# A change to a kernel

A Trainium2 kernel in raw Bass. Each change is traced through the code before it is run; then its result is given, and at the end why.

## The inputs

From the reference program:

~~~python
kernel_name = 'mk_cond_resid_d2_seqx_r8_1b612b'
_drawn_inputs = setup_inputs
def setup_inputs(seed: int=0):
    np.random.seed(seed)
    _w = jnp.asarray
    def _rec_inputs():
        import jax
        import jax.numpy as jnp
        _rk = jax.random.key(seed)
        x = -0.000125 + 0.9999 * jax.random.normal(jax.random.fold_in(_rk, 1), (64, 32, 512), jnp.float32)
        _lenS = 32 - jax.random.randint(jax.random.fold_in(_rk, 7), (64,), 0, max(1, 32 // 4) + 1, jnp.int32)
        _lenS2 = 32 - jax.random.randint(jax.random.fold_in(_rk, 8), (64,), 0, max(1, 32 // 4) + 1, jnp.int32)
        condB_codebook = -0.0625 + 0.715345 * jax.random.normal(jax.random.fold_in(_rk, 11), (64,), jnp.float32)
        itok_B_0_15 = jax.random.randint(jax.random.fold_in(_rk, 12), (64,), 0, 16, jnp.int32)
        return (x, condB_codebook, itok_B_0_15)
    x, condB_codebook, itok_B_0_15 = _rec_inputs()
    def _L0_cond_setup():
        import jax, jax.numpy as jnp
        import numpy as np
        GROUP = 128
        LORA_ALPHA = 32.0
        LORA_RANK = 64
        key = jax.random.key(seed)
        k1, k2, k3, k4 = jax.random.split(key, 4)
        O, I = (512, 512)
        x = jax.random.normal(k1, (4, 256, I), dtype=jnp.float32)
        weight = jax.random.normal(k2, (O, I), dtype=jnp.float32) * 0.02
        wg = weight.reshape(O, I // GROUP, GROUP)
        scale_log = jnp.log(jnp.clip(jnp.max(jnp.abs(wg), axis=2, keepdims=True), 1e-05))
        codebook = jnp.array([-1.0, -0.25, 0.0, 1.0], dtype=jnp.float32)
        lora_A = jax.random.normal(k3, (LORA_RANK, I), dtype=jnp.float32) * 0.02
        lora_B = jax.random.normal(k4, (O, LORA_RANK), dtype=jnp.float32) * 0.02
        return {'x': x, 'weight': weight, 'scale_log': scale_log, 'codebook': codebook, 'lora_A': lora_A, 'lora_B': lora_B}
    _L0_cond_all = _L0_cond_setup()
    _L0_cond_in = {k: v for k, v in _L0_cond_all.items() if k in ('weight', 'scale_log', 'lora_A', 'lora_B')}
    del _L0_cond_all
    def _L1_cond_setup():
        import jax, jax.numpy as jnp
        import numpy as np
        B, C, T = (64, 32, 512)
        S, D = (16, 32)
        key = jax.random.key(seed)
        k1, k2, k3 = jax.random.split(key, 3)
        x = jax.random.normal(k1, (B, C, T), dtype=jnp.float32)
        condition = jax.random.randint(k2, (B,), 0, S, dtype=jnp.int64)
        bound = float(np.sqrt(6.0 / C))
        weights = jax.random.uniform(k3, (S, C, D), dtype=jnp.float32, minval=-bound, maxval=bound)
        return {'x': x, 'condition': condition, 'weights': weights}
    _L1_cond_all = _L1_cond_setup()
    _L1_cond_in = {k: v for k, v in _L1_cond_all.items() if k in ('weights',)}
    del _L1_cond_all
    return {'x': x, 'condB_codebook': condB_codebook, 'itok_B_0_15': itok_B_0_15, 'L0_cond_weight': _L0_cond_in['weight'], 'L0_cond_scale_log': _L0_cond_in['scale_log'], 'L0_cond_lora_A': _L0_cond_in['lora_A'], 'L0_cond_lora_B': _L0_cond_in['lora_B'], 'L1_cond_weights': _L1_cond_in['weights']}
def setup_inputs(seed=0):
    import zlib
    import numpy as np
    out = dict(_drawn_inputs(seed))
    spreads = {}
    factors = {}
    for name, (base, spread) in spreads.items():
        noise = np.random.default_rng([zlib.crc32(name.encode()), seed]).standard_normal(out[name].shape)
        drawn = base * np.exp(spread * noise) if base else spread * noise
        out[name] = jnp.asarray(drawn.astype(out[name].dtype))
    for name, factor in factors.items():
        out[name] = (out[name] * factor).astype(out[name].dtype)
    return out
~~~

## The kernel

This version passes the check below.

~~~python
from contextlib import ExitStack
import concourse.bass as bass
from concourse import mybir
ALU = mybir.AluOpType
ACT = mybir.ActivationFunctionType
F32 = mybir.dt.float32
F32R = mybir.dt.float32r
I32 = mybir.dt.int32
AX_X = mybir.AxisListType.X
P = 128
BIG = 1.5e38
SLOTS = 8
LORA_SCALE = 32.0 / 64.0
LOG2E = 1.4426950408889634
LN2_HI = 0.693359375
LN2_LO = -2.12194440e-4
ROUND = 1.5 * 2.0 ** 23 + 127.0
EXP_COEFFS = [1 / 5040.0, 1 / 720.0, 1 / 120.0, 1 / 24.0, 1 / 6.0, 0.5, 1.0]
def build(nc, x, codebook, tokens, weight, scale_log, lora_a, lora_b, experts, out):
    B, C, T = x.shape
    O, I = weight.shape
    R = lora_a.shape[0]
    L = codebook.shape[0]
    G = scale_log.shape[1]
    NE = experts.shape[0]
    PB = P // C
    RT = B * C // P
    OC = O // P
    IC = I // P
    HALVES = 2
    HO = O // HALVES
    UH = OC // HALVES
    NB_OUT = 3
    STORES = ((4, 4, 4, 4), (4, 4, 4, 2, 1, 1))
    LT = 2
    SHARED_SLOT = SLOTS - 1
    POOL_ADD_AT = (9,11,13)
    POOL_SLOTS = (4, 3)
    PE_UNITS = 1
    KEEP_WARM = (8,0)
    WARM_UP = 10
    Z_FIRST = (15,0,1)
    EARLY = sum(Z_FIRST)
    LATE_HIGH = 11
    TURN_AT = (12,13)
    assert G == IC and T == I and L == 64
    x_rows = x.rearrange("b c t -> (b c) t").rearrange("(r p) t -> p r t", p=P)
    out_rows = out.rearrange("b c t -> (b c) t").rearrange("(r p) t -> p r t", p=P)
    picked_dram = nc.dram_tensor("picked_dram", (B, C * C), F32, kind="Internal").ap()
    with ExitStack() as ctx:
        def sb(name, shape, dt=F32):
            return ctx.enter_context(nc.sbuf_tensor(name, shape, dt))
        def bank(name, shape):
            return ctx.enter_context(nc.psum_tensor(name, shape, F32))
        def sem(name):
            return ctx.enter_context(nc.semaphore(name))
        x_sb = sb("x_sb", [P, RT, T])
        w_sb = sb("w_sb", [P, OC, I])
        la_sb = sb("la_sb", [R, I])
        lb_sb = sb("lb_sb", [P, OC, R])
        slog = sb("slog", [P, OC, G])
        cb_raw = sb("cb_raw", [P, L])
        tok_sb = sb("tok_sb", [B, 1], I32)
        picked = sb("picked", [B, C * C])
        blocks = sb("blocks", [P, RT, P])
        ident = sb("ident", [P, P])
        cb = sb("cb", [P, L])
        half_cb = sb("half_cb", [P, L])
        cbmax = sb("cbmax", [P, 2])
        tree = sb("tree", [P, L + 1])
        used = sb("used", [P, L])
        unused = sb("unused", [P, L])
        level = sb("level", [P, L])
        held = sb("held", [P, L + 1])
        step = sb("step", [P, L])
        step_up = sb("step_up", [P, L])
        key = sb("key", [P, L])
        match = sb("match", [P, SLOTS, L])
        junk = sb("junk", [P, L])
        top = sb("top", [P, SLOTS])
        top_step = sb("top_step", [P, SLOTS])
        base = sb("base", [P, 1])
        count = sb("count", [P, 1])
        count_i = sb("count_i", [P, 1], I32)
        warm_sb = sb("warm_sb", [P, 1])
        NSC = OC * G
        e_x = sb("e_x", [P, NSC])
        e_t = sb("e_t", [P, NSC])
        e_k = sb("e_k", [P, NSC])
        e_r = sb("e_r", [P, NSC])
        e_2k = sb("e_2k", [P, NSC])
        e_p = sb("e_p", [P, 2, NSC])
        scale = sb("scale", [P, OC, G])
        rscale = sb("rscale", [P, OC, G])
        scale_diag = sb("scale_diag", [P, PE_UNITS, G, P])
        lora_sb = sb("lora_sb", [P, I])
        HI = UH * I
        lbt = sb("lbt", [R, O])
        norm = sb("norm", [P, HI])
        jump = sb("jump", [P, SLOTS, HI])
        acc = sb("acc", [P, HI])
        diff = acc
        quant = w_sb
        m_hi = sb("m_hi", [P, IC, O], F32R)
        m_lo = sb("m_lo", [P, IC, O], F32R)
        z_hi = sb("z_hi", [P, RT, IC, P], F32R)
        z_lo = sb("z_lo", [P, RT, IC, P], F32R)
        z_sb = x_sb
        out_sb = x_sb
        delta_ps = bank("delta_ps", [P, UH, I])
        turn_ps = bank("turn_ps", [P, IC, P])
        z_ps = [bank(f"z_ps{i}", [P, IC, P]) for i in range(2)]
        out_ps = bank("out_ps", [P, NB_OUT, 512])
        out_bank = [out_ps[:, k].rearrange("p (i n) -> p i n", i=IC) for k in range(NB_OUT)]
        turn_bank = [turn_ps[:], out_bank[2], turn_ps[:], z_ps[0][:]]
        early_z = [z_ps[0][:], z_ps[1][:], out_bank[0], out_bank[1]]
        def pool_adds(h, s):
            return h * POOL_SLOTS[0] + s - 1
        def z_bank_no(r):
            return r % (4 if r < EARLY else 2)
        lora_in = sem("lora_in")
        slog_in = sem("slog_in")
        cb_in = sem("cb_in")
        tok_in = sem("tok_in")
        w_in = [sem(f"w_in{u}") for u in range(OC)]
        XD = RT // LT
        x_in = [sem(f"x_in{i}") for i in range(XD)]
        picked_in = sem("picked_in")
        gather_started = sem("gather_started")
        blocks_clear = sem("blocks_clear")
        picked_ready = sem("picked_ready")
        pool_step = sem("pool_step")
        ident_ready = sem("ident_ready")
        blocks_ready = sem("blocks_ready")
        lbt_turned = sem("lbt_turned")
        lbt_ready = sem("lbt_ready")
        delta_ready = sem("delta_ready")
        delta_used = sem("delta_used")
        lora_saved = sem("lora_saved")
        picked_out = sem("picked_out")
        scale_ready = sem("scale_ready")
        scale_diag_ready = sem("scale_diag_ready")
        top_matched = sem("top_matched")
        top_step_picked = sem("top_step_picked")
        jump_ready = sem("jump_ready")
        pool_sum_ready = sem("pool_sum_ready")
        quant_ready = sem("quant_ready")
        warm = sem("warm")
        z_copied = sem("z_copied")
        turned = sem("turned")
        m_hi_ready = sem("m_hi_ready")
        m_lo_ready = sem("m_lo_ready")
        z_ready = sem("z_ready")
        z_hi_ready = sem("z_hi_ready")
        z_lo_ready = sem("z_lo_ready")
        out_ready = sem("out_ready")
        out_copied = sem("out_copied")
        stored = sem("stored")
        dve_step = sem("dve_step")
        search_step = sem("search_step")
        block = ctx.enter_context(nc.Block())
        @block.sync
        def _(sp):
            sp.dma_start(tok_sb[:], tokens.rearrange("(b o) -> b o", o=1)).then_inc(tok_in, 16)
            sp.dma_start(slog[:], scale_log.rearrange("(u p) g one -> p u (g one)", p=P)).then_inc(slog_in, 16)
            sp.dma_start(lb_sb[:], lora_b.rearrange("(u p) r -> p u r", p=P)).then_inc(lora_in, 16)
            sp.dma_start(la_sb[:], lora_a).then_inc(lora_in, 16)
            def load_w(u):
                sp.dma_start(w_sb[:, u], weight[u * P:(u + 1) * P]).then_inc(w_in[u], 16)
            def load_x(i):
                rows = slice(i * LT, (i + 1) * LT)
                sp.dma_start(x_sb[:, rows], x_rows[:, rows]).then_inc(x_in[i], 16)
            sp.wait_ge(gather_started, 1)
            load_w(0)
            load_w(1)
            sp.wait_ge(picked_ready, 1)
            sp.dma_start(picked_dram, picked[:]).then_inc(picked_out, 16)
            load_x(0)
            sp.wait_ge(picked_out, 16)
            sp.wait_ge(blocks_clear, 1)
            for q in range(PB):
                sp.dma_start(blocks[q * C:(q + 1) * C, :, q * C:(q + 1) * C],
                             picked_dram.rearrange("(r q) (c d) -> q c r d", q=PB, c=C)[q]
                             ).then_inc(blocks_ready, 16)
            for i in range(1, XD):
                load_x(i)
                if i == XD // 2:
                    load_w(2)
                    load_w(3)
            sent = 0
            for h in range(HALVES):
                r = 0
                for k in STORES[h]:
                    sent += 1
                    sp.wait_ge(out_copied, h * RT + r + k)
                    sp.dma_start(out_rows[:, r:r + k, h * HO:(h + 1) * HO],
                                 out_sb[:, r:r + k, h * HO:(h + 1) * HO]).then_inc(stored, 16)
                    r += k
            sp.wait_ge(stored, 16 * sent)
        @block.gpsimd
        def _(pool):
            nc.gpsimd.memset(ident[:], 0.0).then_inc(pool_step, 1)
            pool.wait_ge(pool_step, 1)
            nc.gpsimd.affine_select(out=ident[:], in_=ident[:], compare_op=ALU.not_equal, fill=1.0, base=0,
                                    pattern=[[-1, P]], channel_multiplier=1).then_inc(ident_ready, 1)
            pool.wait_ge(tok_in, 16)
            nc.gpsimd.indirect_dma_start(picked[:], None, experts.rearrange("e c d -> e (c d)"),
                                         bass.IndirectOffsetOnAxis(ap=tok_sb[:, 0:1], axis=0),
                                         engine_sem=gather_started).then_inc(picked_in, 16)
            nc.gpsimd.memset(blocks[:], 0.0).then_inc(blocks_clear, 1)
            pool.wait_ge(picked_in, 16)
            diagonal = picked[:, 0:C * C:C + 1]
            nc.gpsimd.tensor_scalar(diagonal, diagonal, 1.0, None, ALU.add).then_inc(picked_ready, 1)
            pool.wait_ge(top_matched, 1)
            nc.gpsimd.tensor_tensor(match[:], match[:],
                                    step_up[:].rearrange("p (o l) -> p o l", o=1).broadcast_to([P, SLOTS, L]),
                                    ALU.mult).then_inc(top_step_picked, 1)
            def add_step(h, s):
                pool.wait_ge(jump_ready, h * (POOL_SLOTS[0] + 1) + s + 1)
                if s > 1:
                    pool.wait_ge(pool_sum_ready, pool_adds(h, s))
                place, cols = (s, slice(0, HI)) if s < POOL_SLOTS[h] else (SHARED_SLOT, slice(I, HI))
                nc.gpsimd.tensor_tensor(jump[:, 0, cols], jump[:, 0, cols], jump[:, place, cols], ALU.add
                                        ).then_inc(pool_sum_ready, 1)
            for s in range(1, POOL_SLOTS[0] + 1):
                add_step(0, s)
            for r in range(RT):
                pool.wait_ge(z_copied, r + 1)
                if r >= LATE_HIGH:
                    pool.wait_ge(z_hi_ready, r + 1)
                flat = z_hi[:, r].rearrange("p i n -> p (i n)")
                nc.gpsimd.tensor_tensor(z_lo[:, r].rearrange("p i n -> p (i n)"), z_sb[:, r],
                                        flat.bitcast(F32), ALU.subtract).then_inc(z_lo_ready, 1)
                if r in POOL_ADD_AT:
                    add_step(1, POOL_ADD_AT.index(r) + 1)
        @block.scalar
        def _(act):
            act.dma_start(cb_raw[:], codebook.rearrange("(o l) -> o l", o=1).broadcast_to([P, L])
                          ).then_inc(cb_in, 16)
            act.wait_ge(ident_ready, 1)
            nc.scalar.activation(warm_sb[:], ident[:, 0:1], ACT.Copy).then_inc(warm, 1)
            act.wait_ge(lbt_turned, 1)
            nc.scalar.activation(lbt[:], turn_ps[0:R].rearrange("p a b -> p (a b)"), ACT.Copy,
                                 scale=LORA_SCALE).then_inc(lbt_ready, 1)
            act.wait_ge(scale_ready, 1)
            for u in range(PE_UNITS):
                for g in range(G):
                    nc.scalar.activation(scale_diag[:, u, g], ident[:], ACT.Copy,
                                         scale=scale[:, u, g:g + 1]).then_inc(scale_diag_ready, 1)
            act.wait_ge(delta_ready, UH)
            act.wait_ge(delta_used, 1)
            nc.scalar.activation(lora_sb[:], delta_ps[:, 1], ACT.Copy).then_inc(lora_saved, 1)
            def high_z(r):
                act.wait_ge(z_ready, r + 1)
                bank = early_z[z_bank_no(r)]
                if r < LATE_HIGH:
                    nc.scalar.activation(z_hi[:, r], bank, ACT.Copy).then_inc(z_hi_ready, 1)
                nc.scalar.activation(z_sb[:, r], bank.rearrange("p i n -> p (i n)"), ACT.Copy
                                     ).then_inc(z_copied, 1)
            def late_high(r):
                act.wait_ge(z_copied, r + 1)
                nc.scalar.activation(z_hi[:, r].rearrange("p i n -> p (i n)"), z_sb[:, r], ACT.Copy
                                     ).then_inc(z_hi_ready, 1)
            def high_m(u):
                act.wait_ge(turned, u + 1)
                nc.scalar.activation(m_hi[:, :, u * P:(u + 1) * P], turn_bank[u], ACT.Copy).then_inc(m_hi_ready, 1)
            def copy_out(n):
                h, r = n // RT, n % RT
                act.wait_ge(out_ready, n + 1)
                nc.scalar.activation(out_sb[:, r, h * HO:(h + 1) * HO], out_ps[:, n % NB_OUT, 0:HO],
                                     ACT.Copy).then_inc(out_copied, 1)
            for u in range(UH):
                for r in range(sum(Z_FIRST[:u]), sum(Z_FIRST[:u + 1])):
                    high_z(r)
                high_m(u)
            for r in range(sum(Z_FIRST[:UH]), EARLY):
                high_z(r)
            for r in range(RT):
                if r + EARLY < RT:
                    high_z(r + EARLY)
                copy_out(r)
                if r + LATE_HIGH < RT:
                    late_high(r + LATE_HIGH)
                if r == TURN_AT[0]:
                    high_m(2)
                if r == TURN_AT[1]:
                    high_m(3)
            for n in range(RT, 2 * RT):
                copy_out(n)
        @block.tensor
        def _(pe):
            pe.wait_ge(ident_ready, 1)
            for _ in range(WARM_UP):
                nc.tensor.matmul(delta_ps[:, 0, 0:P], ident[:], ident[:], start=True, stop=True)
            pe.wait_ge(lora_in, 32)
            for u in range(OC):
                last = nc.tensor.transpose(turn_ps[0:R, u, :], lb_sb[:, u, :], ident[:])
            last.then_inc(lbt_turned, 1)
            def delta(u):
                if u == 0:
                    pe.wait_ge(lbt_ready, 1)
                if u == UH:
                    pe.wait_ge(delta_used, 1)
                if u == UH + 1:
                    pe.wait_ge(lora_saved, 1)
                nc.tensor.matmul(delta_ps[:, u % UH], lbt[:, u * P:(u + 1) * P], la_sb[:], start=True,
                                 stop=True).then_inc(delta_ready, 1)
            def make_z(r):
                pe.wait_ge(x_in[r // (RT // XD)], 16)
                if r == 0:
                    pe.wait_ge(blocks_ready, 16 * PB)
                before = [t for t in range(r) if z_bank_no(t) == z_bank_no(r)]
                if before:
                    pe.wait_ge(z_copied, before[-1] + 1)
                for i in range(IC):
                    last = nc.tensor.matmul(early_z[z_bank_no(r)][:, i, :], x_sb[:, r, i * P:(i + 1) * P], blocks[:, r, :],
                                            start=True, stop=True)
                last.then_inc(z_ready, 1)
            def turn(u):
                pe.wait_ge(quant_ready, u + 1)
                if u == 0:
                    pe.wait_ge(scale_diag_ready, PE_UNITS * G)
                if u == 2:
                    pe.wait_ge(m_lo_ready, 1)
                if u == 3:
                    pe.wait_ge(z_copied, RT)
                own = slice(u * P, (u + 1) * P)
                for i in range(IC):
                    chunk = slice(i * P, (i + 1) * P)
                    if u >= PE_UNITS:
                        last = nc.tensor.transpose(turn_bank[u][:, i, :], quant[:, u, chunk], ident[:])
                        continue
                    nc.tensor.matmul(turn_bank[u][:, i, :], quant[:, u, chunk], scale_diag[:, u, i], start=True, stop=False)
                    if i == u:
                        nc.tensor.matmul(turn_bank[u][:, i, :], ident[:], ident[:], start=False, stop=False)
                    last = nc.tensor.matmul(turn_bank[u][:, i, :], la_sb[:, chunk], lbt[:, own], start=False, stop=True)
                last.then_inc(turned, 1)
            def product(n):
                h, r = n // RT, n % RT
                if r == 0:
                    pe.wait_ge(m_hi_ready, (h + 1) * UH)
                    pe.wait_ge(m_lo_ready, (h + 1) * UH)
                if h == 0:
                    pe.wait_ge(z_hi_ready, r + 1)
                    pe.wait_ge(z_lo_ready, r + 1)
                    before = [t for t in range(EARLY) if z_bank_no(t) == 2 + n]
                    if before:
                        pe.wait_ge(z_copied, before[-1] + 1)
                if n >= NB_OUT:
                    pe.wait_ge(out_copied, n - NB_OUT + 1)
                dst = out_ps[:, n % NB_OUT, 0:HO]
                cols = slice(h * HO, (h + 1) * HO)
                k = 0
                for i in range(IC):
                    for zz, mm in ((z_lo, m_hi), (z_hi, m_lo), (z_hi, m_hi)):
                        last = nc.tensor.matmul(dst, zz[:, r, i, :], mm[:, i, cols], start=(k == 0),
                                                stop=(k == 3 * IC - 1))
                        k += 1
                last.then_inc(out_ready, 1)
            delta(0)
            delta(1)
            for _ in range(KEEP_WARM[0]):
                nc.tensor.matmul(out_ps[:, 2, 0:P], ident[:], ident[:], start=True, stop=True)
            delta(2)
            delta(3)
            for _ in range(KEEP_WARM[1]):
                nc.tensor.matmul(out_ps[:, 2, 0:P], ident[:], ident[:], start=True, stop=True)
            make_z(0)
            for r in range(1, Z_FIRST[0]):
                make_z(r)
            turn(0)
            for r in range(Z_FIRST[0], sum(Z_FIRST[:2])):
                make_z(r)
            turn(1)
            for r in range(sum(Z_FIRST[:UH]), EARLY):
                make_z(r)
            for r in range(RT):
                if r + EARLY < RT:
                    make_z(r + EARLY)
                product(r)
                if r == TURN_AT[0]:
                    turn(2)
                if r == TURN_AT[1]:
                    turn(3)
            for n in range(RT, 2 * RT):
                product(n)
        @block.vector
        def _(dve):
            done = [0]
            def run(ins):
                done[0] += 1
                ins.then_inc(dve_step, 1)
                return done[0]
            def need(n):
                dve.wait_ge(dve_step, n)
            V = nc.vector
            dve.wait_ge(slog_in, 16)
            s_in = slog[:].rearrange("p u g -> p (u g)")
            a = run(V.tensor_scalar(e_x[:], s_in, -87.0, 88.0, ALU.max, ALU.min))
            dve.wait_ge(cb_in, 16)
            b = run(V.tensor_reduce(cbmax[:, 0:1], cb_raw[:], AX_X, ALU.max, apply_absolute_value=True))
            need(a)
            a = run(V.tensor_scalar(e_t[:], e_x[:], LOG2E, ROUND, ALU.mult, ALU.add))
            need(b)
            b = run(V.tensor_scalar(cbmax[:, 1:2], cbmax[:, 0:1], 1e-8, None, ALU.max))
            need(a)
            a = run(V.tensor_scalar(e_k[:], e_t[:], ROUND, None, ALU.subtract))
            need(b)
            b = run(V.reciprocal(cbmax[:, 0:1], cbmax[:, 1:2]))
            need(a)
            a = run(V.scalar_tensor_tensor(e_r[:], e_k[:], -LN2_HI, e_x[:], ALU.mult, ALU.add))
            need(b)
            b = run(V.tensor_scalar(cb[:], cb_raw[:], cbmax[:, 0:1], None, ALU.mult))
            need(a)
            a = run(V.scalar_tensor_tensor(e_r[:], e_k[:], -LN2_LO, e_r[:], ALU.mult, ALU.add))
            need(b)
            b = run(V.tensor_scalar(half_cb[:], cb[:], 0.5, None, ALU.mult))
            run(V.tensor_scalar(e_2k[:].bitcast(I32), e_t[:].bitcast(I32), 23, None, ALU.logical_shift_left))
            run(V.memset(tree[:, 0:1], -BIG))
            run(V.memset(tree[:, L:L + 1], BIG))
            run(V.memset(held[:, 0:1], 0.0))
            need(b)
            b = run(V.tensor_tensor(tree[:, 1:L], half_cb[:, 0:L - 1], half_cb[:, 1:L], ALU.add))
            need(a)
            a = run(V.tensor_scalar(e_p[:, 0], e_r[:], EXP_COEFFS[0], None, ALU.mult))
            n_exp = 1
            s = L // 4
            while s >= 1:
                nodes, low, high = tree[:, s:L:2 * s], tree[:, 0:L:2 * s], tree[:, 2 * s:L + 1:2 * s]
                need(b)
                b = run(V.tensor_tensor(nodes, nodes, low, ALU.max))
                need(a)
                a = run(V.scalar_tensor_tensor(e_p[:, n_exp % 2], e_p[:, (n_exp - 1) % 2], EXP_COEFFS[n_exp],
                                               e_r[:], ALU.add, ALU.mult))
                n_exp += 1
                need(b)
                b = run(V.tensor_tensor(nodes, nodes, high, ALU.min))
                s //= 2
            while n_exp < len(EXP_COEFFS):
                need(a)
                a = run(V.scalar_tensor_tensor(e_p[:, n_exp % 2], e_p[:, (n_exp - 1) % 2], EXP_COEFFS[n_exp],
                                               e_r[:], ALU.add, ALU.mult))
                n_exp += 1
            need(b)
            b = run(V.tensor_tensor(used[:], tree[:, 0:L], tree[:, 1:L + 1], ALU.is_lt))
            need(a)
            scale_flat = scale[:].rearrange("p u g -> p (u g)")
            a = run(V.scalar_tensor_tensor(scale_flat, e_p[:, (n_exp - 1) % 2], 1.0, e_2k[:], ALU.add, ALU.mult))
            need(b)
            b = run(V.tensor_scalar(unused[:], used[:], -1.0, 1.0, ALU.mult, ALU.add))
            b2 = run(V.tensor_tensor(level[:], used[:], cb[:], ALU.mult))
            k1 = run(V.tensor_scalar(key[:], used[:], 2 * BIG, -BIG, ALU.mult, ALU.add))
            need(a)
            a = run(V.reciprocal(rscale[:].rearrange("p u g -> p (u g)"), scale_flat))
            dve.sem_inc(scale_ready, 1)
            need(b2)
            b = run(V.tensor_tensor_scan(held[:, 1:L + 1], unused[:], level[:], 0.0, ALU.mult, ALU.add))
            need(k1)
            k1 = run(V.tensor_tensor(key[:], key[:], tree[:, 0:L], ALU.min))
            need(b)
            b = run(V.tensor_tensor(step[:], held[:, 1:L + 1], held[:, 0:L], ALU.subtract))
            need(k1)
            k1 = run(V.max(top[:], key[:]))
            need(b)
            b = run(V.scalar_tensor_tensor(step_up[:], tree[:, 0:L], -BIG, step[:], ALU.is_gt, ALU.mult))
            run(V.scalar_tensor_tensor(junk[:], tree[:, 0:L], -BIG, step[:], ALU.is_equal, ALU.mult,
                                       accum_out=base[:]))
            c = run(V.tensor_reduce(count[:], used[:], AX_X, ALU.add))
            delta_flat = delta_ps[:].rearrange("p u i -> p (u i)")
            used_levels = []
            def half_of_w(h):
                return w_sb[:, h * UH:(h + 1) * UH].rearrange("p u i -> p (u i)")
            def by_scale(flat):
                return flat.rearrange("p (k i) -> p k i", i=I // G)
            def of_groups(scales, h):
                one = scales[:, h * UH:(h + 1) * UH].rearrange("p u (g o) -> p (u g) o", o=1)
                return one.broadcast_to([P, UH * G, I // G])
            def add_lora(h):
                for u in range(h * UH, (h + 1) * UH):
                    dve.wait_ge(w_in[u], 16)
                dve.wait_ge(delta_ready, (h + 1) * UH)
                return run(V.tensor_tensor(half_of_w(h), half_of_w(h), delta_flat, ALU.add))
            def normalize(h, lora_added):
                need(lora_added)
                if h == 0:
                    dve.sem_inc(delta_used, 1)
                return run(V.tensor_tensor(by_scale(norm[:]), by_scale(half_of_w(h)), of_groups(rscale, h),
                                           ALU.mult))
            def quantize(h, normalized):
                need(normalized)
                def step_over(s):
                    return V.tensor_scalar(jump[:, s], norm[:], top[:, s:s + 1], top_step[:, s:s + 1],
                                           ALU.is_gt, ALU.mult)
                for s in range(POOL_SLOTS[h]):
                    step_over(s).then_inc(jump_ready, 1)
                mine = range(POOL_SLOTS[h], SLOTS)
                j = {s: run(step_over(s)) for s in mine[0:3]}
                need(j[mine[1]])
                a = run(V.scalar_tensor_tensor(acc[:], jump[:, mine[0]], base[:, 0:1], jump[:, mine[1]],
                                               ALU.add, ALU.add))
                for s in mine[2:]:
                    if s + 1 in mine:
                        j[s + 1] = run(step_over(s + 1))
                    need(max(j[s], a))
                    cols = slice(0, HI)
                    if s == SHARED_SLOT:
                        dve.sem_inc(jump_ready, 1)
                        cols = slice(0, I)
                    a = run(V.tensor_tensor(acc[:, cols], acc[:, cols], jump[:, s, cols], ALU.add))
                if h == 0:
                    need(levels_counted)
                    used_levels.append(dve.value_load(count_i[0:1, 0:1], min_val=1, max_val=L))
                with dve.If(used_levels[0] > SLOTS + 1):
                    need(a)
                    dve.wait_ge(pool_sum_ready, pool_adds(h, POOL_SLOTS[h] + 1))
                    first = h * (2 * L + 2)
                    V.memset(acc[:], 0.0).then_inc(search_step, 1)
                    with dve.Fori(0, L) as k:
                        V.tensor_scalar(jump[:, 1], norm[:], tree[:, bass.ds(k, 1)], step[:, bass.ds(k, 1)],
                                        ALU.is_gt, ALU.mult).then_inc(search_step, 1)
                        dve.wait_ge(search_step, k * 2 + (first + 2))
                        V.tensor_tensor(acc[:], acc[:], jump[:, 1], ALU.add).then_inc(search_step, 1)
                        dve.wait_ge(search_step, k * 2 + (first + 3))
                    V.memset(jump[:, 0], 0.0).then_inc(search_step, 1)
                    dve.wait_ge(search_step, first + 2 * L + 2)
                need(a)
                for v in range(UH):
                    u = h * UH + v
                    cols = slice(v * I, (v + 1) * I)
                    dve.wait_ge(pool_sum_ready, pool_adds(h, POOL_SLOTS[h] + v))
                    n = run(V.tensor_tensor(acc[:, cols], acc[:, cols], jump[:, 0, cols], ALU.add))
                    need(n)
                    n = run(V.tensor_tensor(diff[:, cols], acc[:, cols], norm[:, cols], ALU.subtract))
                    need(n)
                    if u < PE_UNITS:
                        V.tensor_tensor(quant[:, u], diff[:, cols], norm[:, cols], ALU.add).then_inc(quant_ready, 1)
                        continue
                    n = run(V.tensor_tensor(acc[:, cols], diff[:, cols], norm[:, cols], ALU.add))
                    need(n)
                    lora = lora_sb[:] if u == 1 else delta_ps[:, v]
                    if u == 1:
                        dve.wait_ge(lora_saved, 1)
                    for g in range(G):
                        group = slice(g * P, (g + 1) * P)
                        n = run(V.scalar_tensor_tensor(quant[:, u, group], acc[:, v * I + g * P:v * I + (g + 1) * P],
                                                       scale[:, u, g:g + 1], lora[:, group],
                                                       ALU.mult, ALU.add))
                    need(n)
                    own = quant[:, u, u * P:(u + 1) * P]
                    V.tensor_tensor(own, own, ident[:], ALU.add).then_inc(quant_ready, 1)
            def low_m(u):
                dve.wait_ge(m_hi_ready, u + 1)
                cols = slice(u * P, (u + 1) * P)
                V.tensor_tensor(m_lo[:, :, cols], turn_bank[u], m_hi[:, :, cols].bitcast(F32),
                                ALU.subtract).then_inc(m_lo_ready, 1)
            need(c)
            levels_counted = run(V.tensor_copy(count_i[:], count[:]))
            need(max(k1, b))
            V.tensor_tensor(match[:], top[:].rearrange("p (s o) -> p s o", o=1).broadcast_to([P, SLOTS, L]),
                            key[:].rearrange("p (o l) -> p o l", o=1).broadcast_to([P, SLOTS, L]),
                            ALU.is_equal).then_inc(top_matched, 1)
            lora_added = add_lora(0)
            normalized = normalize(0, lora_added)
            dve.wait_ge(top_step_picked, 1)
            slots_known = run(V.tensor_reduce(top_step[:], match[:], AX_X, ALU.add))
            need(slots_known)
            quantize(0, normalized)
            low_m(0)
            low_m(1)
            quantize(1, normalize(1, add_lora(1)))
            low_m(2)
            low_m(3)
INPUTS = ["x", "condB_codebook", "itok_B_0_15", "L0_cond_weight", "L0_cond_scale_log", "L0_cond_lora_A",
          "L0_cond_lora_B", "L1_cond_weights"]
def kernel(**inputs):
    import numpy as np
    import concourse.bacc as bacc
    from concourse.bass_utils import run_bass_kernel_spmd
    nc = bacc.Bacc("TRN2", target_bir_lowering=False, num_devices=1)
    arrays, args = {}, []
    for name in INPUTS:
        a = np.ascontiguousarray(inputs[name])
        arrays[f"in_{name}"] = a
        args.append(nc.dram_tensor(f"in_{name}", a.shape, mybir.dt.from_np(a.dtype), kind="ExternalInput").ap())
    shape = inputs["x"].shape
    args.append(nc.dram_tensor("out_0", shape, F32, kind="ExternalOutput").ap())
    build(nc, *args)
    r = run_bass_kernel_spmd(nc, [arrays], core_ids=[0])
    return r.results[0]["out_0"]
~~~

## The check

Each version is built for the chip and then run in the instruction-level simulator with its race detector on. The run must end, and the outputs must be finite and agree with the reference within bounds. A version can fail by a data race, a semaphore race, a deadlock, NaN or inf, wrong values, a read of memory that it has not written, or a refusal by the build. The simulator fills memory that was never written with NaN and refuses most reads of bytes that still belong to an earlier tile.

## Change 1, to the kernel above

~~~diff
--- before.py
+++ after.py
@@ -39,10 +39,11 @@
     PE_UNITS = 1
     KEEP_WARM = (8,0)
     WARM_UP = 10
-    Z_FIRST = (15,0,1)
+    Z_FIRST = (14,1,1)
     EARLY = sum(Z_FIRST)
+    M_PARTS = (slice(0, 2), slice(2, 4))
     LATE_HIGH = 11
-    TURN_AT = (12,13)
+    TURN_AT = (13,14)
     assert G == IC and T == I and L == 64
     x_rows = x.rearrange("b c t -> (b c) t").rearrange("(r p) t -> p r t", p=P)
     out_rows = out.rearrange("b c t -> (b c) t").rearrange("(r p) t -> p r t", p=P)
@@ -263,7 +264,9 @@
                                      ).then_inc(z_hi_ready, 1)
             def high_m(u):
                 act.wait_ge(turned, u + 1)
-                nc.scalar.activation(m_hi[:, :, u * P:(u + 1) * P], turn_bank[u], ACT.Copy).then_inc(m_hi_ready, 1)
+                for part in M_PARTS:
+                    nc.scalar.activation(m_hi[:, part, u * P:(u + 1) * P], turn_bank[u][:, part], ACT.Copy
+                                         ).then_inc(m_hi_ready, 1)
             def copy_out(n):
                 h, r = n // RT, n % RT
                 act.wait_ge(out_ready, n + 1)
@@ -321,7 +324,7 @@
                 if u == 0:
                     pe.wait_ge(scale_diag_ready, PE_UNITS * G)
                 if u == 2:
-                    pe.wait_ge(m_lo_ready, 1)
+                    pe.wait_ge(m_lo_ready, len(M_PARTS))
                 if u == 3:
                     pe.wait_ge(z_copied, RT)
                 own = slice(u * P, (u + 1) * P)
@@ -337,9 +340,6 @@
                 last.then_inc(turned, 1)
             def product(n):
                 h, r = n // RT, n % RT
-                if r == 0:
-                    pe.wait_ge(m_hi_ready, (h + 1) * UH)
-                    pe.wait_ge(m_lo_ready, (h + 1) * UH)
                 if h == 0:
                     pe.wait_ge(z_hi_ready, r + 1)
                     pe.wait_ge(z_lo_ready, r + 1)
@@ -352,6 +352,9 @@
                 cols = slice(h * HO, (h + 1) * HO)
                 k = 0
                 for i in range(IC):
+                    for k_part, part in enumerate(M_PARTS):
+                        if r == 0 and i == part.start:
+                            pe.wait_ge(m_lo_ready, ((h + 1) * UH - 1) * len(M_PARTS) + k_part + 1)
                     for zz, mm in ((z_lo, m_hi), (z_hi, m_lo), (z_hi, m_hi)):
                         last = nc.tensor.matmul(dst, zz[:, r, i, :], mm[:, i, cols], start=(k == 0),
                                                 stop=(k == 3 * IC - 1))
@@ -549,10 +552,11 @@
                     own = quant[:, u, u * P:(u + 1) * P]
                     V.tensor_tensor(own, own, ident[:], ALU.add).then_inc(quant_ready, 1)
             def low_m(u):
-                dve.wait_ge(m_hi_ready, u + 1)
                 cols = slice(u * P, (u + 1) * P)
-                V.tensor_tensor(m_lo[:, :, cols], turn_bank[u], m_hi[:, :, cols].bitcast(F32),
-                                ALU.subtract).then_inc(m_lo_ready, 1)
+                for k, part in enumerate(M_PARTS):
+                    dve.wait_ge(m_hi_ready, u * len(M_PARTS) + k + 1)
+                    V.tensor_tensor(m_lo[:, part, cols], turn_bank[u][:, part], m_hi[:, part, cols].bitcast(F32),
+                                    ALU.subtract).then_inc(m_lo_ready, 1)
             need(c)
             levels_counted = run(V.tensor_copy(count_i[:], count[:]))
             need(max(k1, b))
~~~

### Trace

1. The diff, hunk by hunk.
 - Constants: `Z_FIRST` goes from (15,0,1) to (14,1,1), `M_PARTS` = slices 0:2 and 2:4 is new, and `TURN_AT` goes from (12,13) to (13,14).
 - `high_m` (ACT): one copy becomes two, each reading half of `turn_bank[u]` and incrementing `m_hi_ready`.
 - `turn` (PE): the u == 2 wait on `m_lo_ready` goes from 1 to 2.
 - `product` (PE), first part: the r == 0 waits on `m_hi_ready` and `m_lo_ready` are removed.
 - `product`, inner loop: waits on `m_lo_ready` appear at i == 0 and i == 2.
 - `low_m` (DVE): two subtractions, each behind its own `m_hi_ready` count and each incrementing `m_lo_ready`.

2. Z_FIRST. RT = 64*32/128 = 16 and EARLY = 14+1+1 = 16, the same sum as before. PE order is make_z 0..13, turn(0), make_z(14), turn(1), make_z(15). ACT order is high_z 0..13, high_m(0), high_z(14), high_m(1), high_z(15). The two orders agree. make_z(14) uses bank number 2 and waits `z_copied` 11 (r = 10), which ACT increments before high_m(0). make_z(15) waits 12. Neither wait depends on later PE work.

3. Can product(0) overwrite z tile 14? Its destination is `out_ps` bank 0, which is early_z[2]. `before` is [2, 6, 10, 14], so it waits `z_copied` 15. product(1) waits 16 for r = 15. product(2) writes out bank 2, which held turn(1). Its last reader is low_m(1) part 1, increment 4 of `m_lo_ready`, and product(0) waits for 4 at i == 2 on the same queue.

4. Counts in `product`. For h = 0, i = 0 the wait is (2-1)*2+0+1 = 3, and at i = 2 it is 4. Increments 1 and 2 are low_m(0), and 3 and 4 are low_m(1) parts 0 and 1. Columns 0:256 for i = 0, 1 need u = 0 and u = 1 part 0, which is count 3; i = 2, 3 need count 4. For h = 1 the waits are 7 and 8, and the total is 4*2 = 8. Each count is exact.

5. Does removing the `m_hi_ready` wait expose `m_hi`? The matmul with `m_hi` at i = 0 follows `m_lo_ready` 3. The DVE op that gives it sits behind `dve.wait_ge(m_hi_ready, u * len(M_PARTS) + k + 1)` = 3, and only ACT increments that semaphore, so ACT copies 1, 2 and 3 are complete. Count 4 covers the other part, and 7 and 8 do the same for h = 1. The removed wait is implied.

6. turn(2) writes `turn_ps`, last read by high_m(0) and low_m(0). `m_lo_ready` 2 covers both low_m(0) parts, and `m_hi_ready` 2 stands behind the second. turn(3) writes `z_ps[0]` and waits `z_copied` 16, unchanged.

7. Deadlock with the later TURN_AT? PE runs product(13), turn(2), product(14), turn(3), product(15), product(16). ACT runs copy_out(13), high_m(2), copy_out(14), high_m(3), copy_out(15). product(15) needs `out_copied` 13 and product(16) needs 14, both ahead of any blocked ACT item. turn(2) needs `quant_ready` 3, so DVE needs pool sums from Pool's r = 9, 11, 13. Pool r = 13 needs `z_hi_ready` 14, from late_high(13) in ACT's r = 2 trip. No cycle forms.

8. Shapes and dtypes. `turn_bank[u][:, part]` is [128, 2, 128] F32, 1024 bytes into the bank for part 1. `m_hi[:, part, cols]` has the same shape in F32R, and its bitcast keeps 4-byte elements. DVE takes one PSUM input and one SBUF input, both starting at partition 0. SBUF use is unchanged.

9. What do neighbouring engines do in the bank? `turn_bank[u]` is IC*P*4 = 2048 bytes per partition, one whole PSUM bank. ACT issues part 0 (columns 0:256), then part 1 (256:512), with no wait between them. At `m_hi_ready` = 2u+1, DVE is released and reads columns 0:256 of the same bank on all 128 partitions. ACT's part 1 is then starting to read columns 256:512. Does any line order them? ACT waits only on `turned`, and DVE's first part waits only for part 0's increment. Nothing does. Before the change, DVE waited for the only ACT copy, so the reads were serial.

10. Both accesses are reads of disjoint bytes, so is this harmless? The Trainium skill's PSUM page says that two engines must not access one bank and quadrant at once, read against read and disjoint columns included; the chip raises a collision and readers mostly get wrong data. All four quadrants are shared here. The timing gives real overlap for u = 0 if DVE is already waiting, which it is: low_m(0) directly follows quantize(0). The same pattern recurs for u = 1, 2 and 3.

11. Does the passing code keep this rule elsewhere? ACT's copy of `delta_ps[:, 1]` waits `delta_used` as well as `delta_ready`. DVE's `add_lora(0)` only reads that bank, and PE waits for `delta_used` itself before delta(2). That ACT wait orders a read against a read, which byte dependencies alone would not require. No pair of engines in the old code was found sharing a bank unordered.

12. Weighing. Counts, bank reuse, the `m_hi` chain and progress all close. Values in a model without collisions would be right. The remaining fault is the unordered ACT part 1 read beside the DVE part 0 read in one PSUM bank, met first in `turn_ps` at u = 0. It is reported if the detector treats same-bank reads as a conflict, as the chip does. That last point is the uncertainty; the forecast is a PSUM bank conflict.

Verdict before the run: it fails with a data race (chance of passing: 36 in 100).

### Result

The version failed with a data race.

~~~text
PsumBankConflict: PSUM bank conflict (core 0): DVE READ(turn_ps) and the earlier Activation READ(turn_ps) both use PSUM bank 2, partitions 0-31, and nothing orders them: the earlier instruction is Activation instruction #35 and engine DVE is only synchronized with Activation instructions through #34.
Prior Instruction I-226 : ACT Activation out=[dt.float32r@m_hi_set+1024:[[2048, 128], [512, 2], [1, 128]]] in=[dt.float32@turn_ps_set+256:[[512, 128], [1, 256]], 0, 1, 0] func=ActivationFunctionType.Copy  update:S[m_hi_ready]++1
Current Instruction I-1098 : DVE TensorTensor wait:S[m_hi_ready]>=1 out=[dt.float32r@m_lo_set:[[2048, 128], [512, 2], [1, 128]]] in=[dt.float32@turn_ps_set:[[512, 128], [1, 256]], dt.float32@m_hi_set:[[2048, 128], [512, 2], [1, 128]]] op=AluOpType.subtract  update:S[m_lo_ready]++1
~~~

## Trying a fix

Step 9 found it: I-1098 is `low_m(0)` part 0, released by `m_hi_ready` 1, and I-226 is ACT's part 1 read of `turn_ps`, bank 2. DVE must wait for both ACT copies of each `u`; `low_m` is the one place serving all four.

~~~diff
--- before.py
+++ after.py
@@ -554,6 +554,6 @@
             def low_m(u):
                 cols = slice(u * P, (u + 1) * P)
-                for k, part in enumerate(M_PARTS):
-                    dve.wait_ge(m_hi_ready, u * len(M_PARTS) + k + 1)
+                dve.wait_ge(m_hi_ready, (u + 1) * len(M_PARTS))
+                for part in M_PARTS:
                     V.tensor_tensor(m_lo[:, part, cols], turn_bank[u][:, part], m_hi[:, part, cols].bitcast(F32),
                                     ALU.subtract).then_inc(m_lo_ready, 1)
~~~

DVE now waits for `m_hi_ready` 2, 4, 6 and 8, so for each `u` both ACT copies end before DVE's first read of that turn's result. Both split loops and PE's waits on `m_lo_ready` 3, 4, 7 and 8 remain. ACT reaches each second copy without needing DVE's part 0, so no cycle arises. The remaining risk is a fault hidden in the later turns or in out-bank reuse; recounting those waits finds none. Chance of passing: 93 in 100.

The patched version passed the check.

The run confirms the count: with `m_hi_ready` 2, 4, 6 and 8 awaited, the conflict is gone and nothing else shows; the patched version was not run on a chip. It is a cure. It gives up the overlap of DVE's part 0 with ACT's part 1, and the odd `m_hi_ready` counts now release nothing. "the one place serving all four" is false: `high_m` serves all four too, and one undivided ACT copy there, with the `m_hi_ready` counts in `low_m` changed to match, would also put every DVE read of a turn result after ACT's.

## Why change 1 failed

The deciding rule is in the message and on the Trainium skill's PSUM page: two engines must not use one bank and quadrant at once, reads against reads and disjoint columns included. Before the change, a single ACT copy and `dve.wait_ge(m_hi_ready, u + 1)` kept it.

A chip would be harmed whenever the reads overlap: that page measured the pair as an error with mostly wrong data (this kernel: not run).

The trace in hindsight. The forecast was right, and steps 9 and 10 decided it. One phrase in step 10 is unfounded: "if DVE is already waiting, which it is". Of `quant_ready`, `turn(0)` needs only 1, while `quantize(0)` still has its v = 1 pass to do before `low_m(0)`, so the code does not show DVE waiting. The finding never needed that timing, since the message rests on missing synchronization.

Step 7 also overstates one need: outside the search branch, `quant_ready` 3 needs `pool_sum_ready` 6, so Pool's r = 9 and 11 but not r = 13. That one gives the seventh sum, which `quant_ready` 4 and the search branch need. Its conclusion of no deadlock does not depend on this, and the patched version, which keeps `TURN_AT` at (13,14), ran to its end.

The first run settles step 12's doubt whether the checker treats two reads of one bank as a conflict.

To carry over. When a PSUM evacuation by one engine is split so that a second engine can start on the first part, check whether the parts share a bank and quadrant. Disjoint columns and read-only access do not make the overlap safe. Where they share one, some wait must order each read of one engine against each read of the other in that bank, the later parts included.
